# A change to a kernel

A Trainium2 kernel in raw Bass. Each change is traced through the code before it is run; then its result is given, and at the end why.

## The inputs

From the reference program:

~~~python
kernel_name = 'mk_dlrm_tower_d1_rec_r8_f91a1b'
~~~

The reference program's inputs, by name, type and shape:

~~~text
dense_ctx: float32 [2048, 16]
ids: int32 [2048, 39]
tbl_0: float32 [1000, 16]
tbl_1: float32 [1000, 16]
tbl_2: float32 [125000, 16]
tbl_3: float32 [12500, 16]
tbl_4: float32 [12500, 16]
tbl_5: float32 [1000, 16]
tbl_6: float32 [125000, 16]
tbl_7: float32 [12500, 16]
tbl_8: float32 [125000, 16]
tbl_9: float32 [12500, 16]
tbl_10: float32 [1000, 16]
tbl_11: float32 [1250, 16]
tbl_12: float32 [125000, 16]
tbl_13: float32 [125000, 16]
tbl_14: float32 [1000, 16]
tbl_15: float32 [12500, 16]
tbl_16: float32 [125000, 16]
tbl_17: float32 [1000, 16]
tbl_18: float32 [1250, 16]
tbl_19: float32 [1250, 16]
tbl_20: float32 [125000, 16]
tbl_21: float32 [125000, 16]
tbl_22: float32 [12500, 16]
tbl_23: float32 [12500, 16]
tbl_24: float32 [1000, 16]
tbl_25: float32 [1000, 16]
tbl_26: float32 [125000, 16]
tbl_27: float32 [1250, 16]
tbl_28: float32 [125000, 16]
tbl_29: float32 [125000, 16]
tbl_30: float32 [12500, 16]
tbl_31: float32 [12500, 16]
tbl_32: float32 [1000, 16]
tbl_33: float32 [125000, 16]
tbl_34: float32 [1000, 16]
tbl_35: float32 [125000, 16]
tbl_36: float32 [12500, 16]
tbl_37: float32 [1000, 16]
tbl_38: float32 [12500, 16]
W_top1: float32 [272, 512]
b_top1: float32 [512]
W_top2: float32 [512, 256]
b_top2: float32 [256]
W_top3: float32 [256, 1]
L0_rec_W0: float32 [128, 1521]
L0_rec_W1: float32 [128, 4992]
~~~

## The kernel

This version passes the check below. Lines that stand in the diff are not repeated here, as marked.

~~~python
import numpy as np
import concourse.bass as bass
from concourse import mybir
from contextlib import ExitStack
F = 39
D = 16
B = 2048
H = 128
SHIFTS = (F + 1) // 2
PER_TILE = 3
KT = -(-SHIFTS // PER_TILE)
ROWS = PER_TILE * F
TB = 128
TILES = B // TB
CB = 32
COLS = CB * D
CPT = TB // CB
TPI = 2
CPI = CPT * TPI
NB = TB * TPI
ITERS = B // NB
Q = COLS // 128
QB = CB // Q
FO = F + 1
ET = 4
# ... lines 26 to 42 stand in the diff
    return (it, c - 1) if c else (it - 1, CPI - 1)
def cin_tower(nc, dense_t, ids, tables, w_top1, b_top1, w_top2, b_top2, w_top3, w0, w1,
              select, identity, out):
    f32, f32r, i32 = mybir.dt.float32, mybir.dt.float32r, mybir.dt.int32
    ALU = mybir.AluOpType
    ACT = mybir.ActivationFunctionType
    ctx = ExitStack()
    with ctx:
        def sb(name, shape, dt=f32):
            return ctx.enter_context(nc.sbuf_tensor(name, shape, dt))
        def ps(name, shape, dt=f32):
            return ctx.enter_context(nc.psum_tensor(name, shape, dt))
        def sem(name):
            return ctx.enter_context(nc.semaphore(name))
        SELECTED = ROWS + SHIFTS * F + 2 * FO
        select_r = sb("select_r", [2 * F, SELECTED], f32r)
        ident = sb("ident", [128, 128])
        w0_hi = sb("w0_hi", [ROWS, KT, H], f32r)
        w0_lo = sb("w0_lo", [ROWS, KT, H], f32r)
        w1T = sb("w1T", [H, F, H])
        wt1_cin = sb("wt1_cin", [128, 2, H1])
        wt1_dense = sb("wt1_dense", [D, H1])
        wt2 = sb("wt2", [128, M1, H2])
        wt3 = sb("wt3", [128, M2])
        bias1 = sb("bias1", [128, M1])
        bias2 = sb("bias2", [128, M2])
        ids_sb = [sb(f"ids_sb{n}", [128, F], i32) for n in range(2)]
        e_rows = [sb(f"e_rows{n}", [128, F * D]) for n in range(2)]
        e_parts = sb("e_parts", [128, D, 2, F])
        eT = [sb(f"eT{n}", [2 * F, TB, D], f32r) for n in range(2)]
        e3 = [sb(f"e3_{n}", [ROWS, COLS]) for n in range(2)]
        products = sb("products", [ROWS, RING, COLS])
        product_hi = sb("product_hi", [ROWS, RING, COLS], f32r)
        product_lo = sb("product_lo", [ROWS, RING, COLS], f32r)
        x1 = sb("x1", [H, COLS])
        x1T_hi = sb("x1T_hi", [128, Q, H], f32r)
        x1T_lo = sb("x1T_lo", [128, Q, H], f32r)
        e_cols = sb("e_cols", [128, Q, 2, FO], f32r)
        e_diag = sb("e_diag", [128, QB, Q, 2, FO], f32r)
        G = sb("G", [H, FO, 2 * NB])
        staging = G[:, :, :].rearrange("p f b -> p (f b)")
        w0_both = staging[0:ROWS, 0:2 * KT * H].rearrange("p (a k h) -> p a k h", a=2, k=KT)
        w0_sum = w0_both[:, 0, :, :]
        select_f = staging[0:2 * F, 2 * KT * H:2 * KT * H + SELECTED]
        z2 = sb("z2", [H, NB])
        dense_now = sb("dense_now", [D, NB])
# ... lines 89 to 98 stand in the diff
        dense_loaded = sem("dense_loaded")
        mlp_loaded = sem("mlp_loaded")
        select_ready = sem("select_ready")
        diag_initialised = sem("diag_initialised")
        w0_step = sem("w0_step")
        w0_split = sem("w0_split")
        ids_loaded = [sem(f"ids_loaded{n}") for n in range(2)]
        gathered = [sem(f"gathered{n}") for n in range(2)]
        tiles_begun = sem("tiles_begun")
        e_hi_ready = sem("e_hi_ready")
        split_done = sem("split_done")
        eT_in_ps = sem("eT_in_ps")
        eT_ready = sem("eT_ready")
        e3_in_ps = sem("e3_in_ps")
        e3_ready = sem("e3_ready")
        rep_in_ps = sem("rep_in_ps")
# ... lines 115 to 121 stand in the diff
        e_diag_ready = sem("e_diag_ready")
        x1T_in_ps = sem("x1T_in_ps")
# ... lines 124 to 129 stand in the diff
        h1_in_ps = sem("h1_in_ps")
        h1_ready = sem("h1_ready")
        h2_in_ps = sem("h2_in_ps")
        h2_ready = sem("h2_ready")
        y_in_ps = sem("y_in_ps")
        y_ready = sem("y_ready")
        y_stored = sem("y_stored")
        block = ctx.enter_context(nc.Block())
        @block.sync
        def _(sp):
            for slot in range(TPI):
                sp.dma_start(ids_sb[slot][:, :], ids[slot * TB:(slot + 1) * TB, :]).then_inc(ids_loaded[slot], 16)
            sp.dma_start(ident[:, :], identity).then_inc(consts_loaded, 16)
            sp.dma_start(select_f, select).then_inc(consts_loaded, 16)
            sp.dma_start(w0_both, w0).then_inc(w0_loaded, 16)
            sp.dma_start(w1T[:, :, :], w1).then_inc(w1_loaded, 16)
            sp.dma_start(wt1_cin[:, :, :], w_top1[0:2 * H, :].rearrange("(k p) n -> p k n", p=128)).then_inc(mlp_loaded, 16)
            sp.dma_start(wt1_dense[:, :], w_top1[2 * H:2 * H + D, :]).then_inc(mlp_loaded, 16)
            sp.dma_start(wt2[:, :, :], w_top2.rearrange("(k p) n -> p k n", p=128)).then_inc(mlp_loaded, 16)
            sp.dma_start(wt3[:, :], w_top3).then_inc(mlp_loaded, 16)
            sp.dma_start(bias1[:, :], b_top1).then_inc(mlp_loaded, 16)
            sp.dma_start(bias2[:, :], b_top2).then_inc(mlp_loaded, 16)
# ... lines 152 to 163 stand in the diff
                    spread(it, c)
                    if c == 2 and not first:
                        load_dense(it - 1)
                    if c % CPT == 0 and not final:
                        slot = c // CPT
                        sp.wait_ge(gathered[slot], (it + 1) * (16 * F))
                        sp.dma_start(ids_sb[slot][:, :], ids[bass.ds((it + 1) * NB + slot * TB, TB), :]).then_inc(ids_loaded[slot], 16)
            sp.wait_ge(diag_initialised, 1)
            body(0, first=True)
            with sp.Fori(1, ITERS - 1) as it:
                body(it)
            body(ITERS - 1, final=True)
            load_dense(ITERS - 1)
            sp.wait_ge(y_stored, 16 * ITERS)
        @block.gpsimd
        def _(pool):
            def body(it):
                for slot in range(TPI):
                    pool.wait_ge(ids_loaded[slot], it * 16 + 16)
                    after(pool, split_done, (it - 1) * TPI + slot + 1)
                    pool.sem_inc(tiles_begun, 1)
                    for f in range(F):
                        nc.gpsimd.indirect_dma_start(
                            out=e_rows[slot][:, f * D:(f + 1) * D], out_offset=None, in_=tables[f],
                            in_offset=bass.IndirectOffsetOnAxis(ap=ids_sb[slot][:, f:f + 1], axis=0),
                        ).then_inc(gathered[slot], 16)
            body(0)
            with pool.Fori(1, ITERS) as it:
                body(it)
        @block.tensor
# ... lines 194 to 223 stand in the diff
                    after(pe, x1_ready, g)
                pe.wait_ge(hi_ready, g * KT + k + 1)
                rows, slot = rows_of(k), (c * KT + k) % RING
                nc.tensor.matmul(x1_ps[:, :], w0_hi[0:rows, k, :], product_hi[0:rows, slot, :], start=(k == 0), stop=False)
                nc.tensor.matmul(x1_ps[:, :], w0_lo[0:rows, k, :], product_hi[0:rows, slot, :], start=False, stop=False)
# ... lines 229 to 238 stand in the diff
                last.then_inc(e_in_ps, 1)
            def transpose_x1(it, c):
                g = it * CPI + c
                pe.wait_ge(x1_ready, g + 1)
                pe.wait_ge(e_cols_ready, g + 1)
# ... lines 244 to 343 stand in the diff
            pe.wait_ge(mlp_loaded, 6 * 16)
            with pe.Fori(1, ITERS - 1) as it:
                for c in range(CPI):
                    chunk(it, c)
            end = ITERS - 1
            for c in range(CPI):
# ... lines 350 to 442 stand in the diff
            for c in range(CPI):
                chunk(0, c, first=True)
            with act.Fori(1, ITERS - 1) as it:
                for c in range(CPI):
                    chunk(it, c)
            end = ITERS - 1
# ... lines 449 to 460 stand in the diff
            dve.wait_ge(consts_loaded, 32)
            nc.vector.tensor_copy(select_r[:, :], select_f).then_inc(select_ready, 1)
            nc.vector.memset(e_diag[:, :, :, :, :].bitcast(f32), 0.0).then_inc(diag_initialised, 1)
            nc.vector.memset(e_cols[:, :, 0, F].bitcast(f32), 1.0)
            nc.vector.memset(e_cols[:, :, 1, F].bitcast(f32), 0.0)
            dve.wait_ge(w0_loaded, 16)
            nc.vector.memset(w0_both[0:F, 1, 0, :], 0.0).then_inc(w0_step, 1)
            dve.wait_ge(w0_step, 1)
            nc.vector.tensor_tensor(w0_sum, w0_sum, w0_both[:, 1, :, :], ALU.add).then_inc(w0_step, 1)
            dve.wait_ge(w0_step, 2)
# ... lines 471 to 490 stand in the diff
                n, rows = c * KT + k, rows_of(k)
                dve.wait_ge(hi_ready, g * KT + k + 1)
                nc.vector.tensor_tensor(product_lo[0:rows, n % RING, :], products[0:rows, n % RING, :],
                                        product_hi[0:rows, n % RING, :].bitcast(f32), ALU.subtract).then_inc(lo_ready, 1)
            def copy_e(it, c):
                g = it * CPI + c
                dve.wait_ge(e_in_ps, g + 1)
                after(dve, e_diag_ready, g * (16 * QB))
                nc.vector.tensor_copy(e_cols[:, :, :, 0:F], aux_ps[:, 0:Q * 2 * FO].rearrange("p (q a f) -> p q a f", a=2, f=FO)[:, :, :, 0:F]).then_inc(e_cols_ready, 1)
            def lower_x1T(it, c):
                dve.wait_ge(x1T_hi_ready, it * CPI + c + 1)
# ... lines 502 to 514 stand in the diff
                last = chunk_before(it, c)
                for k in range(KT):
                    if k + 1 < KT:
                        multiply(it, c, k + 1)
# ... lines 519 to 535 stand in the diff
            with dve.Fori(1, ITERS - 1) as it:
                for c in range(CPI):
                    chunk(it, c)
            end = ITERS - 1
            for c in range(CPI):
# ... lines 541 to 548 stand in the diff
    copies = np.zeros((2, F, ROWS + SHIFTS * F), np.float32)
    for j in range(F):
        for s in range(PER_TILE):
            copies[:, j, s * F + j] = 1.0
        for s in range(SHIFTS):
            copies[:, (j + s) % F, ROWS + s * F + j] = 1.0
    parts = np.zeros((2, F, 2, FO), np.float32)
    for part in range(2):
        parts[part, np.arange(F), part, np.arange(F)] = 1.0
    select = np.concatenate([copies.reshape(2 * F, -1), parts.reshape(2 * F, -1)], axis=1)
    return {"select": select, "identity": np.eye(128, dtype=np.float32)}
def kernel(**inputs):
    import concourse.bacc as _bacc
    from concourse.bass_utils import run_bass_kernel_spmd as _run
    nc = _bacc.Bacc("TRN2", target_bir_lowering=False, num_devices=1)
    arrays, aps = {}, {}
    given = {name: np.ascontiguousarray(inputs[name]) for name in _INS}
    given.update(_constants())
    w0 = given["L0_rec_W0"].reshape(H, F, F)
    j = np.tile(np.arange(F), KT * PER_TILE)
    k = (j + np.repeat(np.arange(KT * PER_TILE), F)) % F
    both = np.stack([w0[:, j, k], w0[:, k, j]])
    given["L0_rec_W0"] = np.ascontiguousarray(both.reshape(2, H, KT, ROWS).transpose(3, 0, 2, 1))
    given["L0_rec_W1"] = np.ascontiguousarray(given["L0_rec_W1"].reshape(H, H, F).transpose(1, 2, 0))
    given["dense_ctx"] = np.ascontiguousarray(given["dense_ctx"].T)
    for name in ("b_top1", "b_top2", "W_top3"):
        given[name] = np.ascontiguousarray(given[name].reshape(-1, 128).T)
    for name, a in given.items():
        arrays[f"in_{name}_dram"] = a
        aps[name] = nc.dram_tensor(f"in_{name}_dram", a.shape, mybir.dt.from_np(a.dtype), kind="ExternalInput").ap()
    out = nc.dram_tensor("out_0_dram", (B, 1), mybir.dt.float32, kind="ExternalOutput").ap()
    cin_tower(nc, aps["dense_ctx"], aps["ids"], [aps[f"tbl_{f}"] for f in range(F)], aps["W_top1"], aps["b_top1"],
              aps["W_top2"], aps["b_top2"], aps["W_top3"], aps["L0_rec_W0"], aps["L0_rec_W1"],
              aps["select"], aps["identity"], out)
    r = _run(nc, [arrays], core_ids=[0])
    return r.results[0]["out_0_dram"]
~~~

## The check

Each version is built for the chip and then run in the instruction-level simulator with its race detector on. The run must end, and the outputs must be finite and agree with the reference within bounds. A version can fail by a data race, a semaphore race, a deadlock, NaN or inf, wrong values, a read of memory that it has not written, or a refusal by the build. The simulator fills memory that was never written with NaN and refuses most reads of bytes that still belong to an earlier tile. The race detector takes semaphore waits and drains, with what follows from them, as order. Queue order serves between TensorE's matmuls and transposes, except in the row-tile case below; on another engine it does not order a compute instruction's write after an earlier compute instruction's read, whatever the distance. It also counts as data races, when nothing orders them, two engines on one PSUM bank and 32-partition quadrant, reads included; two matmuls from different row tiles of one tiling mode into one bank and quadrant; and two Pool instructions in which different Q7 cores both read or both write the same 16 partitions, the cores being counted from each operand's start partition. A wait on an engine's compute instruction covers its earlier compute instructions. Most reads of SBUF or PSUM bytes last written under another tensor's name are refused, padding included.

## Change 1, to the kernel above

~~~diff
--- before.py
+++ after.py
@@ -26,17 +26,35 @@
 DPB = D // ET
 H1, H2 = 512, 256
 M1, M2 = H1 // 128, H2 // 128
+EC = 2
+MLP1_STEPS = ((6, 0), (6, 2), (6, 4), (6, 6))
+MLP2_STEPS = ((7, 1), (7, 3))
+MLP3_STEP = (7, 5)
 RING = 4
-GROUPS = 5
-PER_GROUP = -(-F // GROUPS)
+REPS = KT + 1
+REP_BANKS = 3
+LAYER1 = (KT + 1, 6 * KT - 2)
 def after(engine, semaphore, value):
     if isinstance(value, int) and value <= 0:
         return
     engine.wait_ge(semaphore, value)
 def rows_of(k):
     return min(PER_TILE, SHIFTS - k * PER_TILE) * F
-def group_fields(n):
-    return range(n * PER_GROUP, min((n + 1) * PER_GROUP, F))
+def fields_at(c, k):
+    first, last = LAYER1
+    n, steps = c * KT + k - first, last - first + 1
+    return range(F * n // steps, F * (n + 1) // steps) if 0 <= n < steps else range(0)
+def rep_bank(c, item):
+    n = c * REPS + item
+    return n % REP_BANKS if n + 1 < CPI * REPS else (n - 2) % REP_BANKS
+def rep_before(c, item):
+    bank, back = rep_bank(c, item), 0
+    while True:
+        item -= 1
+        if item < 0:
+            item, c, back = KT, (c - 1) % CPI, back + 1
+        if rep_bank(c, item) == bank:
+            return back, item
 def chunk_after(it, c):
     return (it, c + 1) if c + 1 < CPI else (it + 1, 0)
 def chunk_before(it, c):
@@ -89,10 +107,11 @@
         h1 = sb("h1", [128, M1, NB])
         h2 = sb("h2", [128, M2, NB])
         y = sb("y", [1, NB])
-        rep_ps = [ps(f"rep_ps{n}", [128, COLS]) for n in range(2)]
+        rep_ps = [ps(f"rep_ps{n}", [128, COLS]) for n in range(REP_BANKS)]
         x1_ps = ps("x1_ps", [H, COLS])
         aux_ps = ps("aux_ps", [128, 512])
-        g_ps = [ps(f"g_ps{n}", [128, 512]) for n in range(Q)]
+        g_ps = [ps(f"g_ps{n}", [128, QB * FO]) for n in range(2)]
+        mlp_ps = ps("mlp_ps", [128, 2, NB])
         consts_loaded = sem("consts_loaded")
         w0_loaded = sem("w0_loaded")
         w1_loaded = sem("w1_loaded")
@@ -115,7 +134,7 @@
         product_ready = sem("product_ready")
         hi_ready = sem("hi_ready")
         lo_ready = sem("lo_ready")
-        x1_in_ps = sem("x1_in_ps")
+        contracted = sem("contracted")
         x1_ready = sem("x1_ready")
         e_in_ps = sem("e_in_ps")
         e_cols_ready = sem("e_cols_ready")
@@ -124,6 +143,7 @@
         x1T_hi_ready = sem("x1T_hi_ready")
         x1T_lo_ready = sem("x1T_lo_ready")
         g_in_ps = sem("g_in_ps")
+        last_g_in_ps = sem("last_g_in_ps")
         g_ready = sem("g_ready")
         z2_in_ps = sem("z2_in_ps")
         z2_ready = sem("z2_ready")
@@ -152,12 +172,12 @@
             def spread(it, c):
                 g = it * CPI + c
                 sp.wait_ge(e_cols_ready, g + 1)
-                after(sp, g_in_ps, g)
+                after(sp, last_g_in_ps, g)
                 for b in range(QB):
                     sp.dma_start(e_diag[b * D:(b + 1) * D, b, :, :, :].rearrange("p q a f -> p (q a f)").bitcast(f32),
                                  e_cols[b * D:(b + 1) * D, :, :, :].rearrange("p q a f -> p (q a f)").bitcast(f32)).then_inc(e_diag_ready, 16)
             def load_dense(it):
-                after(sp, h1_in_ps, 2 * it)
+                after(sp, h1_in_ps, M1 * it)
                 sp.dma_start(dense_now[:, :], dense_t[:, bass.ds(it * NB, NB)]).then_inc(dense_loaded, 16)
             def body(it, first=False, final=False):
                 for c in range(CPI):
@@ -194,30 +214,28 @@
         def _(pe):
             def columns(c):
                 return eT[c // CPT][:, :, :].rearrange("r b d -> r (b d)")[:, c % CPT * COLS:(c % CPT + 1) * COLS]
-            def transpose_e(t, batches, banks):
+            def transpose_e(t, n):
                 pe.wait_ge(split_done, t + 1)
-                for n, bank in zip(batches, banks):
-                    if n > bank:
-                        pe.wait_ge(eT_ready, t * ET + 1)
-                    for m in range(DPB):
-                        last = nc.tensor.transpose(g_ps[bank][0:2 * F, m * TB:(m + 1) * TB],
-                                                   e_parts[:, n * DPB + m, :, :].rearrange("b q f -> b (q f)"), ident[:, :])
-                    last.then_inc(eT_in_ps, 1)
-            def replicate_e3(it, c):
-                g = it * CPI + c
-                if c % CPT == 0:
+                after(pe, eT_ready, t * ET + n)
+                for m in range(DPB):
+                    last = nc.tensor.transpose(aux_ps[0:2 * F, m * TB:(m + 1) * TB],
+                                               e_parts[:, n * DPB + m, :, :].rearrange("b q f -> b (q f)"), ident[:, :])
+                last.then_inc(eT_in_ps, 1)
+            def replicate(it, c, item):
+                g = it * CPI + c
+                if item == 0 and c % CPT == 0:
                     pe.wait_ge(eT_ready, (it * TPI + c // CPT + 1) * ET)
-                after(pe, product_ready, g * KT - 1)
-                nc.tensor.matmul(rep_ps[0][0:ROWS, :], select_r[:, 0:ROWS], columns(c), start=True, stop=True).then_inc(e3_in_ps, 1)
-            def replicate(it, c, k):
-                g = it * CPI + c
-                if k == 1:
-                    pe.wait_ge(e3_ready, g + 1)
+                back, before = rep_before(c, item)
+                if before == 0:
+                    after(pe, e3_ready, g - back + 1)
                 else:
-                    after(pe, product_ready, g * KT + max(k - 1, 0))
-                rows = rows_of(k)
-                nc.tensor.matmul(rep_ps[(k + 1) % 2][0:rows, :], select_r[:, ROWS + k * ROWS:ROWS + k * ROWS + rows],
-                                 columns(c), start=True, stop=True).then_inc(rep_in_ps, 1)
+                    after(pe, product_ready, (g - back) * KT + before)
+                bank = rep_ps[rep_bank(c, item)]
+                if item == 0:
+                    nc.tensor.matmul(bank[0:ROWS, :], select_r[:, 0:ROWS], columns(c), start=True, stop=True).then_inc(e3_in_ps, 1)
+                else:
+                    rows, at = rows_of(item - 1), item * ROWS
+                    nc.tensor.matmul(bank[0:rows, :], select_r[:, at:at + rows], columns(c), start=True, stop=True).then_inc(rep_in_ps, 1)
             def contract(it, c, k):
                 g = it * CPI + c
                 if k == 0:
@@ -229,10 +247,11 @@
                 pe.wait_ge(lo_ready, g * KT + k + 1)
                 last = nc.tensor.matmul(x1_ps[:, :], w0_hi[0:rows, k, :], product_lo[0:rows, slot, :],
                                         start=False, stop=(k == KT - 1))
-                if k == KT - 1:
-                    last.then_inc(x1_in_ps, 1)
+                last.then_inc(contracted, 1)
             def spread_e(it, c):
                 after(pe, x1T_lo_ready, it * CPI + c)
+                if c % CPT == EC:
+                    after(pe, eT_ready, (it * TPI + c // CPT + 2) * ET)
                 for q in range(Q):
                     last = nc.tensor.matmul(aux_ps[:, q * 2 * FO:(q + 1) * 2 * FO], columns(c)[:, q * 128:(q + 1) * 128],
                                             select_r[:, ROWS + SHIFTS * F:SELECTED], start=True, stop=True)
@@ -244,100 +263,87 @@
                 for q in range(Q):
                     last = nc.tensor.transpose(aux_ps[:, q * 128:(q + 1) * 128], x1[:, q * 128:(q + 1) * 128], ident[:, :])
                 last.then_inc(x1T_in_ps, 1)
-            def make_g(it, c):
-                g = it * CPI + c
-                pe.wait_ge(x1T_hi_ready, g + 1)
-                pe.wait_ge(x1T_lo_ready, g + 1)
-                pe.wait_ge(e_diag_ready, (g + 1) * (16 * QB))
-                after(pe, g_ready, Q * g)
-                for q in range(Q):
-                    for n, (x, part) in enumerate(((x1T_hi, 0), (x1T_hi, 1), (x1T_lo, 0))):
-                        last = nc.tensor.matmul(g_ps[q][:, 0:QB * FO], x[:, q, :], e_diag[:, :, q, part, :],
-                                                start=(n == 0), stop=(n == 2))
-                last.then_inc(g_in_ps, 1)
-            def layer1(it, fields, n, bank):
+            def make_g(it, c, q):
+                g = it * CPI + c
+                if q == 0:
+                    pe.wait_ge(x1T_hi_ready, g + 1)
+                    pe.wait_ge(x1T_lo_ready, g + 1)
+                    pe.wait_ge(e_diag_ready, (g + 1) * (16 * QB))
+                after(pe, g_ready, Q * g + q - 1)
+                for n, (x, part) in enumerate(((x1T_hi, 0), (x1T_hi, 1), (x1T_lo, 0))):
+                    last = nc.tensor.matmul(g_ps[q % 2][:, :], x[:, q, :], e_diag[:, :, q, part, :],
+                                            start=(n == 0), stop=(n == 2))
+                last.then_inc(last_g_in_ps if q == Q - 1 else g_in_ps, 1)
+            def layer1(it, fields):
                 for j in fields:
-                    last = nc.tensor.matmul(g_ps[bank][:, 0:NB], w1T[:, j, :], G[:, j, bass.ds(it % 2 * NB, NB)],
-                                            start=(j == group_fields(n)[0]), stop=(j == group_fields(n)[-1]))
-                if fields[-1] == group_fields(n)[-1]:
-                    last.then_inc(z2_in_ps, 1)
-            def mlp1(it, pair):
-                pe.wait_ge(dense_loaded, 16 * (it + 1))
-                pe.wait_ge(z2_ready, (it + 1) * GROUPS)
-                for n in range(2):
-                    m = 2 * pair + n
-                    to = g_ps[1 + pair][:, n * NB:(n + 1) * NB]
-                    mm = slice(m * 128, (m + 1) * 128)
-                    nc.tensor.matmul(to, wt1_cin[:, 0, mm], G[:, F, bass.ds(it % 2 * NB, NB)], start=True, stop=False)
-                    nc.tensor.matmul(to, wt1_dense[:, mm], dense_now[:, :], start=False, stop=False)
-                    last = nc.tensor.matmul(to, wt1_cin[:, 1, mm], z2[:, :], start=False, stop=True)
-                last.then_inc(h1_in_ps, 1)
+                    if j == 0:
+                        pe.wait_ge(g_ready, Q * CPI * (it + 1))
+                        after(pe, y_ready, it)
+                    last = nc.tensor.matmul(mlp_ps[:, 0, :], w1T[:, j, :], G[:, j, bass.ds(it % 2 * NB, NB)],
+                                            start=(j == 0), stop=(j == F - 1))
+                    if j == F - 1:
+                        last.then_inc(z2_in_ps, 1)
+            def mlp1(it, m):
+                mm = slice(m * 128, (m + 1) * 128)
+                to = mlp_ps[:, m % 2, :]
+                if m == 0:
+                    pe.wait_ge(z2_ready, it + 1)
+                    pe.wait_ge(dense_loaded, 16 * (it + 1))
+                if m == 2:
+                    pe.wait_ge(h1_ready, it * M1 + 2)
+                nc.tensor.matmul(to, wt1_cin[:, 0, mm], G[:, F, bass.ds(it % 2 * NB, NB)], start=True, stop=False)
+                nc.tensor.matmul(to, wt1_dense[:, mm], dense_now[:, :], start=False, stop=False)
+                nc.tensor.matmul(to, wt1_cin[:, 1, mm], z2[:, :], start=False, stop=True).then_inc(h1_in_ps, 1)
             def mlp2(it, m):
-                pe.wait_ge(h1_ready, (it + 1) * M1)
+                if m == 0:
+                    pe.wait_ge(h1_ready, (it + 1) * M1)
                 for k in range(M1):
-                    last = nc.tensor.matmul(g_ps[0][:, m * NB:(m + 1) * NB], wt2[:, k, m * 128:(m + 1) * 128], h1[:, k, :],
+                    last = nc.tensor.matmul(mlp_ps[:, m, :], wt2[:, k, m * 128:(m + 1) * 128], h1[:, k, :],
                                             start=(k == 0), stop=(k == M1 - 1))
-                if m == M2 - 1:
-                    last.then_inc(h2_in_ps, 1)
+                last.then_inc(h2_in_ps, 1)
             def mlp3(it):
                 pe.wait_ge(h2_ready, (it + 1) * M2)
                 for k in range(M2):
-                    last = nc.tensor.matmul(g_ps[0][0:1, 0:NB], wt3[:, k:k + 1], h2[:, k, :], start=(k == 0), stop=(k == M2 - 1))
+                    last = nc.tensor.matmul(mlp_ps[0:1, 0, :], wt3[:, k:k + 1], h2[:, k, :], start=(k == 0), stop=(k == M2 - 1))
                 last.then_inc(y_in_ps, 1)
             def chunk(it, c, first=False, final=False):
-                g = it * CPI + c
                 has_last = not (first and c == 0)
                 has_next = not (final and c == CPI - 1)
-                makes_eT = c % CPT == CPT - 1 and has_next
+                makes_eT = c % CPT == EC and not (final and c == CPT + EC)
+                last = chunk_before(it, c)
                 for k in range(KT):
-                    for ahead in ((2, 3) if k == 0 else (k + 3,)):
-                        if ahead < KT:
-                            replicate(it, c, ahead)
-                        elif has_next and ahead == KT:
-                            replicate_e3(*chunk_after(it, c))
+                    for item in ((k + 5, k + 6) if k == KT - 1 else (k + 5,)):
+                        if item < REPS:
+                            replicate(it, c, item)
                         elif has_next:
-                            replicate(*chunk_after(it, c), ahead - KT - 1)
+                            replicate(*chunk_after(it, c), item - REPS)
+                    if has_last:
+                        if k == 0:
+                            spread_e(*last)
+                        if k == 1:
+                            transpose_x1(*last)
+                        if k >= KT - Q:
+                            make_g(*last, k - (KT - Q))
+                    if makes_eT and k >= KT - ET:
+                        if k == KT - ET:
+                            after(pe, x1T_lo_ready, it * CPI + c)
+                        transpose_e(it * TPI + c // CPT + 1, k - (KT - ET))
+                    if not first:
+                        layer1(it - 1, fields_at(c, k))
+                        if (c, k) in MLP1_STEPS:
+                            mlp1(it - 1, MLP1_STEPS.index((c, k)))
+                        if (c, k) in MLP2_STEPS:
+                            mlp2(it - 1, MLP2_STEPS.index((c, k)))
+                        if (c, k) == MLP3_STEP:
+                            mlp3(it - 1)
                     contract(it, c, k)
-                    if k == 0 and has_last:
-                        spread_e(*chunk_before(it, c))
-                    if k == 1 and makes_eT:
-                        after(pe, g_ready, Q * (g - 1))
-                        transpose_e(it * TPI + c // CPT + 1, (0, 1), (1, 2))
-                    if k == 2 and has_last:
-                        transpose_x1(*chunk_before(it, c))
-                    if k == 2 and makes_eT:
-                        transpose_e(it * TPI + c // CPT + 1, (2, 3), (3, 1))
-                    if not first:
-                        if 1 <= c <= GROUPS and 2 <= k <= 4:
-                            pe.wait_ge(g_ready, Q * (g - 1))
-                            fields = group_fields(c - 1)[3 * (k - 2):3 * (k - 1)]
-                            layer1(it - 1, fields, c - 1, 0)
-                        if c == 6 and 2 <= k <= 3:
-                            pe.wait_ge(g_ready, Q * (g - 1))
-                            mlp1(it - 1, k - 2)
-                        if c == 7 and 2 <= k <= 3:
-                            pe.wait_ge(g_ready, Q * (g - 1))
-                            mlp2(it - 1, k - 2)
-                        if c == 7 and k == 5:
-                            mlp3(it - 1)
-                if has_last:
-                    if not first:
-                        if 1 <= c <= GROUPS:
-                            pe.wait_ge(z2_ready, (it - 1) * GROUPS + c)
-                        if c == 6:
-                            pe.wait_ge(h1_ready, it * M1)
-                        if c == 7:
-                            pe.wait_ge(y_ready, it)
-                    if makes_eT:
-                        pe.wait_ge(eT_ready, (it * TPI + c // CPT + 2) * ET)
-                    make_g(*chunk_before(it, c))
             pe.wait_ge(consts_loaded, 32)
-            transpose_e(0, (0, 1, 2, 3), (0, 1, 2, 3))
+            for n in range(ET):
+                transpose_e(0, n)
             pe.wait_ge(select_ready, 1)
             pe.wait_ge(w0_split, 2)
-            replicate_e3(0, 0)
-            replicate(0, 0, 0)
-            replicate(0, 0, 1)
+            for item in range(5):
+                replicate(0, 0, item)
             for c in range(CPI):
                 chunk(0, c, first=True)
             pe.wait_ge(w1_loaded, 16)
@@ -350,93 +356,88 @@
                 chunk(end, c, final=True)
             spread_e(end, CPI - 1)
             transpose_x1(end, CPI - 1)
-            make_g(end, CPI - 1)
-            pe.wait_ge(g_ready, Q * CPI * ITERS)
-            for n in range(GROUPS):
-                if n >= Q:
-                    pe.wait_ge(z2_ready, end * GROUPS + n - Q + 1)
-                layer1(end, group_fields(n), n, n % Q)
-            for pair in range(M1 // 2):
-                mlp1(end, pair)
+            for q in range(Q):
+                make_g(end, CPI - 1, q)
+            layer1(end, range(F))
+            for m in range(M1):
+                mlp1(end, m)
             for m in range(M2):
                 mlp2(end, m)
             mlp3(end)
         @block.scalar
         def _(act):
-            def copy_eT(slot, t, batches, banks):
-                for n, bank in zip(batches, banks):
-                    act.wait_ge(eT_in_ps, t * ET + n + 1)
-                    nc.scalar.copy(eT[slot][:, :, n * DPB:(n + 1) * DPB].rearrange("r b d -> r d b"),
-                                   g_ps[bank][0:2 * F, :].rearrange("r (d b) -> r d b", b=TB)).then_inc(eT_ready, 1)
+            def copy_eT(slot, t, n):
+                act.wait_ge(eT_in_ps, t * ET + n + 1)
+                nc.scalar.copy(eT[slot][:, :, n * DPB:(n + 1) * DPB].rearrange("r b d -> r d b"),
+                               aux_ps[0:2 * F, :].rearrange("r (d b) -> r d b", b=TB)).then_inc(eT_ready, 1)
             def copy_e3(it, c):
                 act.wait_ge(e3_in_ps, it * CPI + c + 1)
-                nc.scalar.copy(e3[c % 2][:, :], rep_ps[0][0:ROWS, :]).then_inc(e3_ready, 1)
+                nc.scalar.copy(e3[c % 2][:, :], rep_ps[rep_bank(c, 0)][0:ROWS, :]).then_inc(e3_ready, 1)
             def round_product(it, c, k):
                 g = it * CPI + c
                 act.wait_ge(product_ready, g * KT + k + 1)
+                after(act, contracted, g * KT + k + 1 - RING)
                 n, rows = c * KT + k, rows_of(k)
                 nc.scalar.copy(product_hi[0:rows, n % RING, :], products[0:rows, n % RING, :]).then_inc(hi_ready, 1)
             def copy_x1(it, c):
-                act.wait_ge(x1_in_ps, it * CPI + c + 1)
+                act.wait_ge(contracted, (it * CPI + c + 1) * KT)
                 nc.scalar.copy(x1[:, :], x1_ps[:, :]).then_inc(x1_ready, 1)
             def round_x1T(it, c):
                 act.wait_ge(x1T_in_ps, it * CPI + c + 1)
                 nc.scalar.copy(x1T_hi[:, :, :].rearrange("p q i -> p (q i)"), aux_ps[:, :]).then_inc(x1T_hi_ready, 1)
-            def copy_g(it, c, banks):
-                act.wait_ge(g_in_ps, it * CPI + c + 1)
-                for q in banks:
-                    nc.scalar.copy(G[:, :, bass.ds(it % 2 * NB + c * CB + q * QB, QB)].rearrange("i f b -> i b f"),
-                                   g_ps[q][:, 0:QB * FO].rearrange("i (b f) -> i b f", f=FO)).then_inc(g_ready, 1)
-            def relu1(it, pair):
-                act.wait_ge(h1_in_ps, it * 2 + pair + 1)
-                for m in (2 * pair, 2 * pair + 1):
-                    nc.scalar.activation(h1[:, m, :], g_ps[1 + pair][:, m % 2 * NB:(m % 2 + 1) * NB], ACT.Relu,
-                                         bias=bias1[:, m:m + 1]).then_inc(h1_ready, 1)
-            def relu2(it):
-                act.wait_ge(h2_in_ps, it + 1)
-                for m in range(M2):
-                    nc.scalar.activation(h2[:, m, :], g_ps[0][:, m * NB:(m + 1) * NB], ACT.Relu,
-                                         bias=bias2[:, m:m + 1]).then_inc(h2_ready, 1)
+            def copy_g(it, c, q):
+                if q == Q - 1:
+                    act.wait_ge(last_g_in_ps, it * CPI + c + 1)
+                else:
+                    act.wait_ge(g_in_ps, (it * CPI + c) * (Q - 1) + q + 1)
+                nc.scalar.copy(G[:, :, bass.ds(it % 2 * NB + c * CB + q * QB, QB)].rearrange("i f b -> i b f"),
+                               g_ps[q % 2][:, :].rearrange("i (b f) -> i b f", f=FO)).then_inc(g_ready, 1)
+            def copy_z2(it):
+                act.wait_ge(z2_in_ps, it + 1)
+                nc.scalar.copy(z2[:, :], mlp_ps[:, 0, :]).then_inc(z2_ready, 1)
+            def relu1(it, m):
+                act.wait_ge(h1_in_ps, it * M1 + m + 1)
+                nc.scalar.activation(h1[:, m, :], mlp_ps[:, m % 2, :], ACT.Relu, bias=bias1[:, m:m + 1]).then_inc(h1_ready, 1)
+            def relu2(it, m):
+                act.wait_ge(h2_in_ps, it * M2 + m + 1)
+                nc.scalar.activation(h2[:, m, :], mlp_ps[:, m, :], ACT.Relu, bias=bias2[:, m:m + 1]).then_inc(h2_ready, 1)
             def store_y(it):
                 act.wait_ge(y_in_ps, it + 1)
                 after(act, y_stored, 16 * it)
-                nc.scalar.copy(y[:, :], g_ps[0][0:1, 0:NB]).then_inc(y_ready, 1)
+                nc.scalar.copy(y[:, :], mlp_ps[0:1, 0, :]).then_inc(y_ready, 1)
                 act.wait_ge(y_ready, it + 1)
                 act.dma_start(out.rearrange("b o -> o b")[:, bass.ds(it * NB, NB)], y[:, :]).then_inc(y_stored, 16)
             def chunk(it, c, first=False, final=False):
                 has_last = not (first and c == 0)
-                has_last2 = not (first and c <= 1)
                 has_next = not (final and c == CPI - 1)
-                makes_eT = c % CPT == CPT - 1 and has_next
+                makes_eT = c % CPT == EC and not (final and c == CPT + EC)
                 last = chunk_before(it, c)
-                next_slot, next_tile = (c // CPT + 1) % TPI, it * TPI + c // CPT + 1
-                if has_last:
-                    copy_x1(*last)
                 for k in range(KT):
-                    if k == 4 and has_next:
-                        copy_e3(*chunk_after(it, c))
                     if k + 1 < KT:
                         round_product(it, c, k + 1)
                     elif has_next:
                         round_product(*chunk_after(it, c), 0)
-                    if k == 0 and has_last2:
-                        copy_g(*chunk_before(*last), (0, 1))
-                    if k == 1 and has_last2:
-                        copy_g(*chunk_before(*last), (2, 3))
-                    if k == 1 and makes_eT:
-                        copy_eT(next_slot, next_tile, (0, 1), (1, 2))
-                    if k == 2 and makes_eT:
-                        copy_eT(next_slot, next_tile, (2, 3), (3, 1))
-                    if k == 2 and has_last:
+                    if k == 0 and has_last:
+                        copy_x1(*last)
+                    if k == 1 and has_last:
                         round_x1T(*last)
+                    if k == KT - 4 and has_next:
+                        copy_e3(*chunk_after(it, c))
+                    if k >= KT - ET and makes_eT:
+                        copy_eT((c // CPT + 1) % TPI, it * TPI + c // CPT + 1, k - (KT - ET))
+                    if k >= KT - Q and has_last:
+                        copy_g(*last, k - (KT - Q))
                     if not first:
-                        if c == 6 and 3 <= k <= 4:
-                            relu1(it - 1, k - 3)
-                        if c == 7 and k == 4:
-                            relu2(it - 1)
-                        if c == 7 and k == 5:
+                        if len(fields_at(c, k)) and fields_at(c, k)[-1] == F - 1:
+                            copy_z2(it - 1)
+                        if (c, k) in MLP1_STEPS:
+                            relu1(it - 1, MLP1_STEPS.index((c, k)))
+                        if (c, k) in MLP2_STEPS:
+                            relu2(it - 1, MLP2_STEPS.index((c, k)))
+                        if (c, k) == MLP3_STEP:
                             store_y(it - 1)
-            copy_eT(0, 0, (0, 1, 2, 3), (0, 1, 2, 3))
+            for n in range(ET):
+                copy_eT(0, 0, n)
             act.wait_ge(mlp_loaded, 6 * 16)
             copy_e3(0, 0)
             round_product(0, 0, 0)
@@ -449,12 +450,14 @@
             for c in range(CPI):
                 chunk(end, c, final=True)
             copy_x1(end, CPI - 1)
-            copy_g(end, CPI - 2, (0, 1, 2, 3))
             round_x1T(end, CPI - 1)
-            copy_g(end, CPI - 1, (0, 1, 2, 3))
-            for pair in range(M1 // 2):
-                relu1(end, pair)
-            relu2(end)
+            for q in range(Q):
+                copy_g(end, CPI - 1, q)
+            copy_z2(end)
+            for m in range(M1):
+                relu1(end, m)
+            for m in range(M2):
+                relu2(end, m)
             store_y(end)
         @block.vector
         def _(dve):
@@ -471,20 +474,22 @@
             nc.vector.tensor_copy(w0_hi[:, :, :], w0_sum).then_inc(w0_split, 1)
             dve.wait_ge(w0_split, 1)
             nc.vector.tensor_tensor(w0_lo[:, :, :], w0_sum, w0_hi[:, :, :].bitcast(f32), ALU.subtract).then_inc(w0_split, 1)
-            def split(t, it, slot):
-                e = e_rows[slot][:, :].rearrange("b (f d) -> b d f", d=D)
+            def split_hi(t, it, slot):
                 dve.wait_ge(gathered[slot], (it + 1) * (16 * F))
                 after(dve, eT_in_ps, ET * t)
-                nc.vector.tensor_copy(e_parts[:, :, 0, :].bitcast(f32r), e).then_inc(e_hi_ready, 1)
+                nc.vector.tensor_copy(e_parts[:, :, 0, :].bitcast(f32r),
+                                      e_rows[slot][:, :].rearrange("b (f d) -> b d f", d=D)).then_inc(e_hi_ready, 1)
+            def split_lo(t, slot):
                 dve.wait_ge(e_hi_ready, t + 1)
-                nc.vector.tensor_tensor(e_parts[:, :, 1, :], e, e_parts[:, :, 0, :], ALU.subtract).then_inc(split_done, 1)
+                nc.vector.tensor_tensor(e_parts[:, :, 1, :], e_rows[slot][:, :].rearrange("b (f d) -> b d f", d=D),
+                                        e_parts[:, :, 0, :], ALU.subtract).then_inc(split_done, 1)
             def multiply(it, c, k):
                 g = it * CPI + c
                 n, rows = c * KT + k, rows_of(k)
                 if k == 0:
                     dve.wait_ge(e3_ready, g + 1)
                 dve.wait_ge(rep_in_ps, g * KT + k + 1)
-                nc.vector.tensor_tensor(products[0:rows, n % RING, :], rep_ps[(k + 1) % 2][0:rows, :],
+                nc.vector.tensor_tensor(products[0:rows, n % RING, :], rep_ps[rep_bank(c, k + 1)][0:rows, :],
                                         e3[c % 2][0:rows, :], ALU.mult).then_inc(product_ready, 1)
             def lower_part(it, c, k):
                 g = it * CPI + c
@@ -502,13 +507,6 @@
                 nc.vector.tensor_tensor(x1T_lo[:, :, :].rearrange("p q i -> p (q i)"), aux_ps[:, :],
                                         x1T_hi[:, :, :].rearrange("p q i -> p (q i)").bitcast(f32),
                                         ALU.subtract).then_inc(x1T_lo_ready, 1)
-            def add_layer1(it, n, bank):
-                dve.wait_ge(z2_in_ps, it * GROUPS + n + 1)
-                if n == 0:
-                    nc.vector.tensor_copy(z2[:, :], g_ps[bank][:, 0:NB]).then_inc(z2_ready, 1)
-                else:
-                    dve.wait_ge(z2_ready, it * GROUPS + n)
-                    nc.vector.tensor_tensor(z2[:, :], g_ps[bank][:, 0:NB], z2[:, :], ALU.add).then_inc(z2_ready, 1)
             def chunk(it, c, first=False, final=False):
                 has_last = not (first and c == 0)
                 has_next = not (final and c == CPI - 1)
@@ -519,17 +517,20 @@
                     elif has_next:
                         multiply(*chunk_after(it, c), 0)
                     lower_part(it, c, k)
-                    if k == 1 and has_last:
+                    if k == 0 and has_last:
                         copy_e(*last)
-                    if k == 3 and has_last:
+                    if k == 2 and has_last:
                         lower_x1T(*last)
-                    if k == 4 and c == 2:
-                        split(it * TPI + 1, it, 1)
-                    if k == 4 and c == 6 and not final:
-                        split(it * TPI + 2, it + 1, 0)
-                    if k == 4 and 1 <= c <= GROUPS and not first:
-                        add_layer1(it - 1, c - 1, 0)
-            split(0, 0, 0)
+                    if c == EC - 1 and k == 4:
+                        split_hi(it * TPI + 1, it, 1)
+                    if c == EC - 1 and k == 6:
+                        split_lo(it * TPI + 1, 1)
+                    if c == CPT + EC - 1 and k == 4 and not final:
+                        split_hi(it * TPI + 2, it + 1, 0)
+                    if c == CPT + EC - 1 and k == 6 and not final:
+                        split_lo(it * TPI + 2, 0)
+            split_hi(0, 0, 0)
+            split_lo(0, 0)
             multiply(0, 0, 0)
             for c in range(CPI):
                 chunk(0, c, first=True)
@@ -541,8 +542,6 @@
                 chunk(end, c, final=True)
             copy_e(end, CPI - 1)
             lower_x1T(end, CPI - 1)
-            for n in range(GROUPS):
-                add_layer1(end, n, n % Q)
 _INS = ["dense_ctx", "ids"] + [f"tbl_{f}" for f in range(F)] + [
     "W_top1", "b_top1", "W_top2", "b_top2", "W_top3", "L0_rec_W0", "L0_rec_W1"]
 def _constants():
~~~

### Trace

1. Hunks in order.
   - Constants: RING=4, REPS=8, REP_BANKS=3, LAYER1=(8,40), the MLP step tables, and helpers `fields_at`, `rep_bank`, `rep_before`.
   - PSUM: three `rep_ps`, two `g_ps` [128,320], one `mlp_ps` [128,2,256], plus `x1_ps` and `aux_ps`.
   - Semaphores: `x1_in_ps` becomes `contracted` (one per k); `last_g_in_ps` is new.
   - SP: `spread` waits on `last_g_in_ps`; `load_dense` waits on M1*it.
   - PE: `transpose_e` uses `aux_ps`; `replicate` covers items 0..7; `spread_e` gains an `eT_ready` wait; `make_g` runs per q; `layer1`, `mlp1`, `mlp2`, `mlp3` use `mlp_ps`; chunk schedule and prologue change.
   - ACT: `copy_eT`, `copy_g`, `copy_z2`, `relu1`, `relu2` run per item; `round_product` waits on `contracted`.
   - DVE: `split` is divided in two, steps move, `add_layer1` is removed.

2. Numbers: F=39, KT=7, CPI=8, TPI=2, CPT=4, Q=4, QB=8, ITERS=8, NB=256. `mlp_ps` is 2*256*4 = 2048 bytes per partition. Padded to banks, the tensors need 3+1+1+2+1 = 8 banks. The placement of the 1280-byte `g_ps` tensors depends on the allocator, which is not printed; nothing is rested on it.

3. Rep banks. n=c*8+item goes to n%3, except n=63, which goes to 61%3=1. The sequence 60..63,0,1,2 is banks 0,1,2,1,0,1,2. Item 0 follows 60, item 1 follows 63, and `rep_before` finds both. Is the shortened distance at n=63 a deadlock? Item 7 of c=7 is issued at PE k=2 and needs product 4, which DVE multiplies at step 3. Before it, DVE needs hi 0..2, e_in_ps (PE k=0) and x1T_hi (from PE k=1), and item 5 was issued at k=0. All precede the waiting matmul, so there is no cycle.

4. Rings. Does `multiply(n)` overwrite `products` still being read by DVE's own `lower_part(n-4)`? `lower_part(n-2)` waited on hi_ready for n-2, which waited on product n-2, a DVE instruction issued after `lower_part(n-4)`. That chain orders it. `product_hi` slot n%4: ACT waits `contracted >= n-3`, so contract n-4 is complete, and product n covers the DVE read. `product_lo` inherits this through hi_ready.

5. `g_ps[q % 2]`: `after(pe, g_ready, Q * g + q - 1)` gives 4g-1 for q=0, which is copy q=2 of chunk g-1, the last use of that bank. `g_in_ps` counts 3 per chunk; ACT waits 3g+q+1. `e_diag` is rewritten only after `last_g_in_ps`. `x1T_hi` is rewritten after ACT itself waited for `last_g_in_ps`. These hold.

6. `G` halves: `layer1(it-1)` starts at c=1,k=1 after g_ready 32*it, and copies for iteration it go to the other half. Fields end at c*7+k=40, (5,5), and `copy_z2` is there too. `mlp1(m=0)` waits z2_ready before overwriting half 0. The split and gather counts also match: tile 2it+1 is split at c=1 and tile 2it+2 at c=5, both before their transposes at c=2 and c=6.

7. `aux_ps` and `eT_ready`. `spread_e` of chunk 2 or 6 waits `(it * TPI + c // CPT + 2) * ET`. For (0,2) this is 8: prologue 4 plus tile 1's 4, correct. For (6,6) it is (12+1+2)*4=60, tiles 0..14, correct. What of the last trip? In `chunk(end, 7, final=True)`, `last` is (7,6), and 6%4 == EC, so the wait is (14+1+2)*4 = 68. `makes_eT` is false for final c=6 on both engines, so `copy_eT` covers tiles 0..15 only, total 64. PE stops there for ever. This is a certain hang, but only near the end of the run.

8. `mlp_ps` while the MLP runs, first at it=1, c=6. PE (6,0) issues `mlp1(0,0)` into half 0; ACT at the end of step 0 runs `relu1(0,0)`, reading half 0. PE (6,2) issues `mlp1(0,1)` into half 1 of the same bank, all four quadrants. Its own waits are only `if m == 0` and `if m == 2`, so m=1 has none. Does another PE wait cover the relu?
   - `contract(c,1)` needs hi_ready 7g+2: ACT's `round_product(c,1)`, issued at step 0 before the relu.
   - `transpose_x1` needs x1_ready: `copy_x1`, also before the relu in step 0.
   - PE k=2 `replicate` item 7 (n=55) follows n=52, item 4, product 3. DVE issues that multiply in step 2 before `lower_part(2)`; its latest hi wait is for k=1, again before the relu. lo_ready 7g+2 gives no more.
   - hi_ready 7g+3, the first that would cover the relu, is waited for by `contract(c,2)`, after `mlp1(0,1)`.
   Nothing therefore orders PE's write against ACT's read of one bank and quadrant. The Trainium skill's PSUM page says a TensorE write and a ScalarE read of the same bank and quadrant collide even at disjoint columns.

9. Is this peculiar to one place? `mlp1(it,3)` at (6,6) follows `transpose_e` n=3, whose wait reaches `copy_eT` n=2 on ACT step 5, after `relu1(2)`; that one is covered in the steady loop. `mlp2(it,1)` at (7,3) against `relu2(0)` at the end of ACT step 1 has no such wait: `round_x1T` and round 2 both precede that relu. The epilogue also issues m=0 and m=1 back to back with no wait.

10. Ranking. The bank conflict in step 8 is unordered on every schedule and arises in iteration 1. The hang in step 7 needs iteration 7, chunk 7. Nothing printed suggests an unsatisfiable raw semaphore wait is found earlier by the build. The forecast is a data race on the `mlp_ps` bank, with the hang behind it.

Verdict before the run: it fails with a data race (chance of passing: 2 in 100).

### Result

The version failed with a data race.

~~~text
PsumBankConflict: PSUM bank conflict (core 0): PE WRITE(mlp_ps) and the earlier Activation READ(mlp_ps) both use PSUM bank 7, partitions 0-31, and nothing orders them: the earlier instruction is Activation instruction #212 and engine PE is only synchronized with Activation instructions through #211.
Prior Instruction I-4653 : ACT Activation wait:S[h1_in_ps]>=R[Activation_tmp_4650] out=[dt.float32@h1_set:[[1024, 128], [1, 256]]] in=[dt.float32@mlp_ps_set:[[512, 128], [1, 256]], dt.float32@bias1_set:[[4, 128], [1, 1]], 1, 0] func=ActivationFunctionType.Relu  update:S[h1_ready]++1
Current Instruction I-2631 :  PE Matmult out=[dt.float32@mlp_ps_set+256:[[512, 128], [1, 256]]] in=[dt.float32@G_set:R[PE_tmp_2601][[20480, 128], [1, 256]], dt.float32@wt1_cin_set+128:[[1024, 128], [1, 128]]] start_tensor_calc=True stop_tensor_calc=False tile_size=(128, 128) tile_position=(0, 0) 
~~~

## Trying a fix

Step 8 found it: the PE WRITE at `mlp_ps_set+256` is `mlp1` m=1, the earlier Activation READ, #212, is `relu1` m=0, and PE is synchronized only through #211. The uncovered sites of step 9 and the `eT_ready` hang of step 7 need mending too.

~~~diff
--- before.py
+++ after.py
@@ -249,7 +249,7 @@
                                         start=False, stop=(k == KT - 1))
                 last.then_inc(contracted, 1)
-            def spread_e(it, c):
+            def spread_e(it, c, made_eT=True):
                 after(pe, x1T_lo_ready, it * CPI + c)
-                if c % CPT == EC:
+                if c % CPT == EC and made_eT:
                     after(pe, eT_ready, (it * TPI + c // CPT + 2) * ET)
                 for q in range(Q):
@@ -290,6 +290,6 @@
                     pe.wait_ge(z2_ready, it + 1)
                     pe.wait_ge(dense_loaded, 16 * (it + 1))
-                if m == 2:
-                    pe.wait_ge(h1_ready, it * M1 + 2)
+                if m > 0:
+                    pe.wait_ge(h1_ready, it * M1 + m)
                 nc.tensor.matmul(to, wt1_cin[:, 0, mm], G[:, F, bass.ds(it % 2 * NB, NB)], start=True, stop=False)
                 nc.tensor.matmul(to, wt1_dense[:, mm], dense_now[:, :], start=False, stop=False)
@@ -298,4 +298,6 @@
                 if m == 0:
                     pe.wait_ge(h1_ready, (it + 1) * M1)
+                else:
+                    pe.wait_ge(h2_ready, it * M2 + m)
                 for k in range(M1):
                     last = nc.tensor.matmul(mlp_ps[:, m, :], wt2[:, k, m * 128:(m + 1) * 128], h1[:, k, :],
@@ -320,5 +322,5 @@
                     if has_last:
                         if k == 0:
-                            spread_e(*last)
+                            spread_e(*last, has_next)
                         if k == 1:
                             transpose_x1(*last)
~~~

Each `mlp1` and `mlp2` write now waits for the relu before it, in loop and epilogue alike. Those relus stand at earlier steps of the scalar schedule and need no later PE work, so no cycle arises. `has_next` is false only in the final chunk 7, which drops the wait for 68 where 64 is the total; `x1T_lo_ready` still guards `aux_ps` there. The remaining risk is a hidden fault elsewhere in so large a rewrite, since the run stopped in iteration 1. Chance of passing: 88 in 100.

The patched version passed the check.

The run confirms that the waits on `h1_ready` and `h2_ready` with the dropped final `eT_ready` wait suffice; the patched version was not run on a chip, and no hunk was tested alone. It cures the fault and gives up only the overlap of a matmul into one half with the relu of the other. "Each `mlp1` and `mlp2` write" is too wide: `mlp1` m=0 follows `copy_z2` through `z2_ready`.

## Why change 1 failed

Two engines on one PSUM bank and quadrant need an order even at disjoint columns: the PSUM page and the check agree. Before the change, each pair's matmuls all came before the one increment that its relus waited for, and in the loop the chunk-end waits on `h1_ready` and `y_ready`, with `mlp3`'s own wait on `h2_ready`, guarded the next writes.

A chip can be harmed: the PSUM page measures `PSUM_COLLISION` and mostly wrong read data when such accesses overlap. Whether these two overlap in time was not run.

The trace in hindsight. The forecast was right. Step 8 decided it: it named the very pair and found the last covering wait to lie before that relu.

Of step 9's places, the `mlp2` pair and the epilogue pair were not run in isolation; the patched version adds a wait at each. Step 9 finds `mlp1(it, 3)` covered in the steady loop through `transpose_e`. The final trip has no such transposes at chunk 6, so there the wait under `m > 0` is what orders it.

Step 7's hang holds by count, but was not run, since the race came first. The patched version drops that wait by passing `has_next` to `spread_e`.

Step 2's unprinted allocator did not matter.

To carry over. When a PSUM tensor's halves share one bank and an evacuation is split from per-pair to per-half, check that every TensorE write to one half is ordered, by its own wait or an earlier one, against the other engine's accesses to the other half in the same quadrants. Count that wait by instruction on the reading engine.
